# A change to a kernel

A Trainium2 kernel in raw Bass. Each change is traced through the code before it is run; then its result is given, and at the end why.

## The inputs

The reference program's inputs, by name, type and shape:

~~~text
x: float32 [12500, 128]
src: int32 [200000]
dst: int32 [200000]
edge_attr_4: float32 [200000, 4]
edge_weight: float32 [200000]
node_vec1: float32 [12500, 1]
L0_gnn_sc_ws: float32 [32, 32]
L0_gnn_sc_wv: float32 [32, 32]
L0_gnn_lin1_ws: float32 [32, 32]
L0_gnn_lin1_wv: float32 [32, 32]
L0_gnn_fc_w1: float32 [8, 64]
L0_gnn_fc_w2: float32 [64, 64]
L0_gnn_fc_w3: float32 [64, 128]
L0_gnn_lin2_ws: float32 [64, 32]
L0_gnn_lin2_wv: float32 [64, 32]
L0_gnn_alpha_w: float32 [64, 1]
~~~

## The kernel

This version passes the check below. Parts that the changes do not touch are left out, as marked.

~~~python
from contextlib import ExitStack
from dataclasses import dataclass
import numpy as np
import concourse.bass as bass
from concourse import mybir
F32 = mybir.dt.float32
I32 = mybir.dt.int32
ALU = mybir.AluOpType
ACT = mybir.ActivationFunctionType
AX_X = mybir.AxisListType.X
P = 128
NODES, DIM = 12500, 128
EDGES = 200000
# ... lines 14 to 16 left out
TILES = 6
GROUP = TILES * P
SLOTS = 4
QUAD = SLOTS * GROUP
ITERS = EDGES // QUAD
assert EDGES - ITERS * QUAD <= GROUP
SEGS = 16
SEG = QUAD // SEGS
UNIT = 2 * SEG
UNITS = QUAD // (2 * UNIT)
EDGES_PAD = (ITERS + 2) * QUAD
GROUPS = (ITERS + 1) * SLOTS
OFFSET = [u * GROUP for u in range(SLOTS)]
PAIRS = TILES // 2
META = 5 * TILES
# ... lines 32 to 34 left out
assert HALF_GROUP == UNIT == PAIRS * P
NO_NODE = 1 << 20
RING = 3
# ... lines 38 to 44 left out
assert STEPS % RING == 0 and (ITERS - 2 - STEPS) % RING == 0 and NB == 2 * REST
# ... lines 46 to 53 left out
assert EARLY0 + EARLY == ITERS - 1 and TAIL == 2 * NB + REST
LAST_ROWS = 112
assert PAIRS * LAST_ROWS >= EDGES - ITERS * QUAD and EDGES - ITERS * QUAD <= HALF_GROUP
# ... lines 57 to 64 left out
class Turn:
    i: object
    phase: int
    full: object
    def ahead(self, k):
        steps = self.phase + k
        return Turn(self.i + k, steps % RING, self.full + steps // RING)
def turn_of(i):
    return Turn(i, i % RING, i // RING)
def turn_in(t, first, k):
    start = turn_of(first)
    return Turn(RING * t + first, start.phase, t + start.full).ahead(k)
def at_least(eng, sem, value):
    if not isinstance(value, int) or value > 0:
        eng.wait_ge(sem, value)
def gnn_kernel(nc, x, src, dst, sh, dist, node_vec, sc_ws, sc_wv, lin1_ws, lin1_wv,
# ... lines 81 to 85 left out
    def node_rows(table, step):
        return table[bass.ds(step * (NB * P), NB * P), :].rearrange("(b p) d -> p b d", p=P)
# ... lines 88 to 99 left out
    def edges(i):
        return bass.ds(i * QUAD, QUAD)
    def src_rows(i):
        return src[edges(i)].rearrange("(u h p j) -> p (u h) j", u=SLOTS, h=HALVES, j=PAIRS)
    def by_halves(ap):
        return ap.rearrange("p u (h j) -> p (u h) j", h=HALVES)
    with ExitStack() as top:
# ... lines 107 to 134 left out
        src_ix = sb("src_ix", [P, RING, SLOTS, TILES], I32)
# ... lines 136 to 138 left out
        with ExitStack() as st:
            def s1(name, shape, dt=F32):
                return sb(name, shape, dt, st)
            def sem(name):
                return st.enter_context(nc.semaphore(name))
# ... lines 144 to 210 left out
            def first_block(eng, k):
                eng.dma_start(xq[:, 0, k], x[k * P:(k + 1) * P, :]).then_inc(first_block_in[k], 16)
            with nc.Block() as block:
                @block.sync
                def _(sp):
# ... lines 216 to 261 left out
                    sp.dma_start(by_halves(src_ix[:, 0]), src_rows(0)).then_inc(first_src, 16)
# ... lines 263 to 274 left out
                def _(pool):
                    def normalize(n):
                        pool.wait_ge(mean_ready, n + 1)
                        at_least(pool, transposed, n - 1)
# ... lines 279 to 300 left out
                def _(act):
# ... lines 302 to 311 left out
                    def evacuate(n):
                        act.wait_ge(lin_done, n + 1)
                        act.wait_ge(scale_set, n // 2 + 1)
                        at_least(act, lin_stored[n % OB], 16 * (n // OB))
# ... lines 316 to 341 left out
                def _(pe):
                    def turn(n):
                        if n <= STEPS:
                            pe.wait_ge(h_ready, n + 1)
                            at_least(pe, hT_ready, n - 1)
# ... lines 347 to 349 left out
                    def product(n):
                        pe.wait_ge(hT_ready, n + 1)
                        at_least(pe, evacuated, n - 1)
# ... lines 353 to 381 left out
                def _(dve):
                    def stats(n):
                        if n > 0:
                            dve.wait_ge(x_in[n % XB], 16 * (len(range(n % XB or XB, n, XB)) + (1 if n < STEPS else REST)))
                        at_least(dve, mean_ready, n - XB + 1)
# ... lines 387 to 519 left out
        with ExitStack() as st:
# ... lines 521 to 523 left out
            def sem(name):
                sems.append(st.enter_context(nc.semaphore(name)))
                return sems[-1]
            key_all = s2("key_all", [P, 2, GROUP])
            harm = s2("harm", [P, RING, SLOTS, 4 * TILES])
            key_of = s2("key_of", [P, RING, SLOTS, TILES])
            near_at_node = s2("near_at_node", [P, RING, SLOTS])
            lin_g = s2("lin_g", [P, SLOTS * TILES, DIM])
# ... lines 532 to 550 left out
            onehot = s2("onehot", [P, SLOTS, TILES, NEAR])
            lin_sh = s2("lin_sh", [P, TILES, 3, MUL])
            dot = s2("dot", [P, TILES, MUL])
            lin_sh0 = s2("lin_sh0", [P, 2, TILES, DIM])
            w_s = s2("w_s", [P, TILES, MUL])
            msg = s2("msg", [P, 2, TILES, MSG + 1])
            early_l2 = s2("early_l2", [P, NB // PAIR, PAIR, L2])
            early_pre = s2("early_pre", [P, NB])
            early_alpha = s2("early_alpha", [P, NB])
            early_gain = s2("early_gain", [P, NB])
            early_count = s2("early_count", [P, NB])
            early_inv = s2("early_inv", [P, NB])
            early_scale = s2("early_scale", [P, NB])
            early_rows = (x_in[:], rows_in[:], hT_in[:].rearrange("p (b d) -> p b d", d=DIM))
            ps_skip = st.enter_context(nc.psum_tensor("ps_skip", [P, NB * P], F32))
            ps_early = ps_skip[:, 0:PAIR * L2].rearrange("p (b c) -> p b c", c=L2)
            ps_h1 = st.enter_context(nc.psum_tensor("ps_h1", [P, 512], F32))
            ps_h2 = st.enter_context(nc.psum_tensor("ps_h2", [P, 512], F32))
            ps_w = st.enter_context(nc.psum_tensor("ps_w", [P, 8 * P], F32))
            ps_near = st.enter_context(nc.psum_tensor("ps_near", [P, 512], F32))
            ps_sums = st.enter_context(nc.psum_tensor("ps_sums", [P, 512], F32))
            ps_meta = st.enter_context(nc.psum_tensor("ps_meta", [P, 512], F32))
            ps_k, ps_quot = ps_meta[:, SLOTS * META:SLOTS * META + SEG], ps_meta[:, 512 - SEG:]
            assert SLOTS * META + 2 * SEG <= 512
            def last_group(i):
                return isinstance(i, int) and i == ITERS
            def sums_bank(i):
                return ps_h1 if last_group(i) else ps_sums
            def ps_nodes(i):
                return sums_bank(i)[:, 0:COLS]
            key_step = sem("key_step")
            early_turned, early_copied, early_done, early_kept = (
                sem("early_turned"), sem("early_copied"), sem("early_done"), sem("early_kept"))
            early_step, early_pre_ready, early_alpha_ready, early_gain_ready, early_ready = (
                sem("early_step"), sem("early_pre_ready"), sem("early_alpha_ready"), sem("early_gain_ready"), sem("early_ready"))
            early_in = [sem(f"early_in{c}") for c in range(RING)]
            rows_stored = sem("rows_stored")
            key_out = [sem(f"key_out{b}") for b in range(GB)]
            src_in = [sem(f"src_in{c}") for c in range(RING)]
            key_in = [sem(f"key_in{c}") for c in range(RING)]
            harm_in = [sem(f"harm_in{c}") for c in range(RING)]
            near_in = [sem(f"near_in{c}") for c in range(RING)]
            dist_landed = [sem(f"dist_landed{c}") for c in range(RING)]
            gathered = [sem(f"gathered{u}") for u in range(SLOTS)]
            far_step, blk_ready = sem("far_step"), sem("blk_ready")
            far_set = sem("far_set")
            square_ready, cut_ready, half_ready = sem("square_ready"), sem("cut_ready"), sem("half_ready")
            k_ready, frac_ready, sine_ready, rbf_ready = sem("k_ready"), sem("frac_ready"), sem("sine_ready"), sem("rbf_ready")
            h1_done, h1_ready, h2_done, h2_ready = sem("h1_done"), sem("h1_ready"), sem("h2_done"), sem("h2_ready")
            w_ready, w_read, msg_ready, sums_ready = sem("w_ready"), sem("w_read"), sem("msg_ready"), sem("sums_ready")
            onehot_ready, lin_sh_ready, dot_ready = sem("onehot_ready"), sem("lin_sh_ready"), sem("dot_ready")
            lin_sh0_ready, w_s_ready, o00_ready, o10_ready = (
                sem("lin_sh0_ready"), sem("w_s_ready"), sem("o00_ready"), sem("o10_ready"))
            lo_added, agg_ready, meta_ready = sem("lo_added"), sem("agg_ready"), sem("meta_ready")
            near_ready, near_copied = sem("near_ready"), sem("near_copied")
            recip_done, quot_ready = sem("recip_done"), sem("quot_ready")
            state_step, near_step, near_out, far_ready, harm_ready = sem("state_step"), sem("near_step"), sem("near_out"), sem("far_ready"), sem("harm_ready")
            x_landed, centered, rows_turned, hT_ready, sc_done, sc_scaled, skip_ready = (
                sem("x_landed"), sem("centered"), sem("rows_turned"), sem("hT_ready"), sem("sc_done"), sem("sc_scaled"), sem("skip_ready"))
            def w_part(i):
                return ps_w[:, 0:TILES * P].rearrange("p (t w c) -> p t w c", t=TILES, c=MUL)[:, :, i, :]
            def held(i):
                return slice(0, TILES, HALVES) if isinstance(i, int) and i == ITERS else slice(0, TILES)
            def landed(s, u):
                if isinstance(s.i, int) and s.i == ITERS:
                    return 16 * (TILES * ITERS + PAIRS)
                return 16 * (TILES * RING * s.full + TILES * (s.phase + 1))
            def wait_rows(eng, s, u):
                eng.wait_ge(gathered[u], landed(s, u))
            def slot_tiles(s, u):
                return lin_g[:, u * TILES:(u + 1) * TILES]
            def loads(s):
                return 16 * (s.full + 1)
            def src_loads(s):
                return 16 * (s.full + (1 if s.phase else 0))
            def ps_slot(u):
                return ps_meta[:, u * META:(u + 1) * META]
            def ps_key(u):
                return ps_slot(u)[:, 4 * TILES:]
            def harm_col(t):
                return 4 * (t % HALVES * PAIRS + t // HALVES)
            def sh_vec(u):
                in_psum = ps_slot(u)[:, 0:4 * TILES].rearrange("p (t m) -> p t m", m=4)
                return in_psum[:, :, 1:4].unsqueeze(3).to_broadcast([P, TILES, 3, MUL])
            def lin_s(s, u):
                return slot_tiles(s, u)[:, :, 0:MUL]
            def lin_v(s, u):
                return slot_tiles(s, u)[:, :, MUL:].rearrange("p t (m c) -> p t m c", m=3)
            REST_X = 16 * REST
            SKIP_STORES = 16 * (REST + STEPS)
            def skip_rows(i):
                return [(b, REST_ROWS[b]) for b in range(REST)] if isinstance(i, int) else [(b, P) for b in range(NB)]
            def skip_block(i, b):
                return STEPS * NB + b if isinstance(i, int) else i * NB + (b - NB)
            KEY_STEPS = HALVES
            NEAR_FIRST, NEAR_PER = GB + 3, 2
            NEAR_STEPS = [NEAR_FIRST + NEAR_PER * (b + 1) for b in range(GB)]
            def early_block(n, b):
                return agg[:, bass.ds((n * NB + b) * COLS, COLS)]
            def early_pairs(n, k):
                return n * (NB // PAIR) + k
            def message(u):
                m = msg[:, u % 2]
                vec = m[:, :, 2 * MUL:MSG].rearrange("p t (m o c) -> p t m o c", m=3, o=2)
                return m[:, :, 0:MUL], m[:, :, MUL:2 * MUL], vec[:, :, :, 0, :], vec[:, :, :, 1, :]
            def spread_m(ap):
                return ap.unsqueeze(2).to_broadcast([P, TILES, 3, MUL])
            assert [s.num for s in sems] == list(range(sems[0].num, sems[0].num + len(sems)))
            with nc.Fori(0, passes):
                nc.sync.sem_clear(range(sems[0].num, sems[0].num + len(sems)))
                nc.all_engine_barrier()
                with nc.Block() as block:
                    @block.sync
                    def _(sp):
                        def load_src(s):
                            sp.dma_start(by_halves(src_ix[:, s.phase]), src_rows(s.i)).then_inc(src_in[s.phase], 16)
                        def load_harm(s):
                            sp.dma_start(harm[:, s.phase].rearrange("p u (h k) -> p (u h) k", h=HALVES),
                                         sh[edges(s.i), :].rearrange("(u h p j) m -> p (u h) (j m)", u=SLOTS, h=HALVES, j=PAIRS)).then_inc(harm_in[s.phase], 16)
                        def load_key(s):
                            sp.dma_start(key_of[:, s.phase], key_table[edges(s.i)].rearrange("(u p t) -> p u t", u=SLOTS, t=TILES)).then_inc(key_in[s.phase], 16)
                        def load_near(s):
                            sp.dma_start(near_at_node[:, s.phase], near_table[bass.ds(s.i * (SLOTS * P), SLOTS * P)].rearrange("(u p) -> p u", p=P),
                                         allow_slow_non_contiguous=True).then_inc(near_in[s.phase], 16)
                        def load_dist(s):
                            part = dist[edges(s.i)].rearrange("(s c) -> s c", c=SEG)
                            sp.dma_start(dist_in[:, s.phase], part.unsqueeze(1).to_broadcast([SEGS, RBF, SEG])).then_inc(dist_landed[s.phase], 16)
# ... lines 678 to 682 left out
                        def store_skip(i):
                            sp.wait_ge(skip_ready, i + 1)
                            if isinstance(i, int):
# ... lines 686 to 689 left out
                        def load_early(s):
                            n = s.i - EARLY0
                            sp.wait_ge(rows_stored, SKIP_STORES + (0 if isinstance(n, int) and n == 0 else 16 * (n - 1)))
                            sp.dma_start(early_rows[s.phase], node_rows(skip_table, n)).then_inc(early_in[s.phase], 16)
                        def store_early(s):
                            n = s.i - EARLY0
                            sp.wait_ge(early_ready, early_pairs(n, NB // PAIR))
                            sp.dma_start(node_rows(out, n), early_rows[s.phase]).then_inc(rows_stored, 16)
# ... lines 698 to 711 left out
                        load_key(turn_of(0))
                        load_near(turn_of(0))
                        load_dist(turn_of(1))
                        for b in range(1, GB):
                            store_keys(b)
                        sp.wait_ge(near_out, 16 * GB)
                        for b in range(1, GB):
                            sp.wait_ge(key_out[b], 16)
                        load_key(turn_of(1))
                        load_near(turn_of(1))
                        load_harm(turn_of(1))
                        load_dist(turn_of(2))
                        def body(s, share=False, early=False, store=False):
                            if share and not isinstance(s.i, int):
                                sp.wait_ge(rows_stored, REST_X + 16 * (s.i - 1))
                                load_step(s.i - 1)
                            if early:
                                load_early(s)
                            at_least(sp, msg_ready, s.i * SLOTS)
                            load_src(s.ahead(2))
                            sp.wait_ge(quot_ready, s.i + 1)
                            load_dist(s.ahead(3))
                            load_harm(s.ahead(2))
                            load_key(s.ahead(2))
                            load_near(s.ahead(2))
                            if share:
                                store_skip(s.i)
                            if store:
                                store_early(s.ahead(-1))
                        body(turn_of(0), share=True)
                        with sp.Fori(0, STEPS // RING) as t:
                            for k in range(RING):
                                body(turn_in(t, 1, k), share=True)
                        with sp.Fori(0, PLAIN // RING) as t:
                            for k in range(RING):
                                body(turn_in(t, 1 + STEPS, k))
                        for i in range(1 + STEPS + PLAIN, EARLY0):
                            body(turn_of(i))
                        body(turn_of(EARLY0), early=True)
                        with sp.Fori(0, (EARLY - 1) // RING) as t:
                            for k in range(RING):
                                body(turn_in(t, EARLY0 + 1, k), early=True, store=True)
                        store_early(turn_of(EARLY0 + EARLY - 1))
                        sp.wait_ge(gathered[0], landed(turn_of(ITERS), 0))
                        sp.wait_ge(gathered[SLOTS - 1], landed(turn_of(ITERS - 1), SLOTS - 1))
                        sp.wait_ge(src_in[0], src_loads(turn_of(RING * (ITERS // RING))))
                        load_src(turn_of(0))
                        for c in range(RING):
                            last = turn_of(ITERS - (ITERS - c) % RING)
                            sp.wait_ge(src_in[c], src_loads(last) + (0 if c else 16))
                            sp.wait_ge(key_in[c], loads(last))
                            sp.wait_ge(harm_in[c], loads(last))
                            sp.wait_ge(near_in[c], loads(last))
                            sp.wait_ge(dist_landed[c], loads(turn_of(ITERS + 1 - (ITERS + 1 - c) % RING)))
                        sp.wait_ge(x_landed, REST_X + 16 * STEPS)
                        for c in range(RING):
                            sp.wait_ge(early_in[c], 16 * len(range(c, EARLY, RING)))
                        sp.wait_ge(rows_stored, SKIP_STORES + 16 * EARLY)
                    @block.gpsimd
                    def _(pool):
                        def gather(s, u, first=False):
                            if not first:
                                if u == 0:
                                    pool.wait_ge(src_in[s.phase], src_loads(s))
                                pool.wait_ge(near_ready, s.i * SLOTS + u - SLOTS + 1)
                                pool.nop(nofuse=True)
                            rows = slice(0, LAST_ROWS if isinstance(s.i, int) and s.i == ITERS else P)
                            tiles = range(TILES)[held(s.i)]
                            for k, t in enumerate(tiles):
                                if not first and k == 2:
                                    pool.wait_ge(h2_done, s.i * SLOTS + u)
                                    pool.nop(nofuse=True)
                                if not first and k == 4:
                                    pool.wait_ge(sums_ready, s.i * SLOTS + u - SLOTS + 1)
                                    pool.nop(nofuse=True)
                                col = t % HALVES * PAIRS + t // HALVES
                                pool.indirect_dma_start(
                                    slot_tiles(s, u)[rows, t, :], None, lin_table,
                                    bass.IndirectOffsetOnAxis(ap=src_ix[rows, s.phase, u, col:col + 1], axis=0)).then_inc(gathered[u], 16)
                        for b in range(OB):
                            pool.wait_ge(lin_stored[b], 16 * (len(range(b, STEPS, OB)) + (REST if b == STEPS % OB else 0)))
                        for u in range(SLOTS):
                            gather(turn_of(0), u, first=True)
                        with pool.Fori(0, (ITERS - 2) // RING) as t:
                            for k in range(RING):
                                for u in range(SLOTS):
                                    gather(turn_in(t, 1, k), u)
                        for u in range(SLOTS):
                            gather(turn_of(ITERS - 1), u)
                        gather(turn_of(ITERS), 0)
                        for u in range(SLOTS):
                            pool.wait_ge(gathered[u], landed(turn_of(ITERS if u == 0 else ITERS - 1), u))
                        pool.dma_reset()
                    @block.tensor
                    def _(pe):
                        def layer1(i, k):
                            i, k = i + k // UNITS, k % UNITS
                            if k == 0:
                                pe.wait_ge(rbf_ready, i + 1)
                            at_least(pe, h1_ready, i * UNITS + k)
                            rows = slice(k * 4 * RBF, (k + 1) * 4 * RBF)
                            for part in range(2):
                                mm = pe.matmul(ps_h1[:, part * SEG:(part + 1) * SEG], w1[rows, 2 * k + part, :], rbf[rows, :],
                                               start=True, stop=True)
                            mm.then_inc(h1_done, 1)
                        def layer2(i, k, first=False):
                            i, k = i + k // UNITS, k % UNITS
                            if first:
                                pe.wait_ge(h1_ready, k + 1)
                            at_least(pe, h2_ready, i * UNITS + k)
                            pe.matmul(ps_h2[:, 0:UNIT], w2[:], h1[:, k % 2, :], start=True, stop=True).then_inc(h2_done, 1)
                        def layer3(i, u):
                            i, u = i + u // SLOTS, u % SLOTS
                            if isinstance(i, int) and (i == ITERS or (i == 0 and u == 0)):
                                pe.wait_ge(h2_ready, i * UNITS + u + 1)
                            at_least(pe, w_read, i * SLOTS + u)
                            cols = h2[:, u % 2, :].rearrange("p (c j) -> p j c", j=PAIRS)
                            for j in range(PAIRS):
                                mm = pe.matmul(ps_w[:, 2 * j * P:(2 * j + 2) * P], cols[:, j, :], w3[:], start=True, stop=True)
                            mm.then_inc(w_ready, 1)
                        def near_layer(i, u):
                            n = i * SLOTS + u
                            pe.wait_ge(msg_ready, n + 1)
                            if isinstance(i, int) and i == ITERS:
                                pe.wait_ge(near_copied, n)
                            for j in range(PAIRS):
                                for half in range(1 if isinstance(i, int) and i == ITERS else HALVES):
                                    t = j * HALVES + half
                                    mm = pe.matmul(ps_near[half * NEAR:(half + 1) * NEAR, 0:MSG + 1], onehot[:, u, t, :], msg[:, u % 2, t, :],
                                                   start=(j == 0), stop=(j == PAIRS - 1))
                            mm.then_inc(near_ready, 1)
                        def segment_sum(i, u):
                            n = i * SLOTS + u
                            pe.wait_ge(near_copied, n + 1)
                            if not last_group(i):
                                pe.wait_ge(agg_ready, n + 1)
                            pe.matmul(ps_nodes(i), far_hot[:, u, :], near_sums[:, u % 2, :], start=True, stop=True).then_inc(sums_ready, 1)
                        def turn_early(n, k):
                            if isinstance(n, int) and n == 0 and k == 0:
# ... lines 851 to 863 left out
                        def turn_rows(i):
                            pe.wait_ge(centered, i + 1)
                            at_least(pe, skip_ready, i)
# ... lines 867 to 880 left out
                        def body(i, share=False, early=False, finish=False, last=False):
                            for u in range(SLOTS):
# ... lines 883 to 891 left out
                                elif not isinstance(i, int) or i > 0:
                                    segment_sum(i - 1, SLOTS - 1)
                                near_layer(i, u)
                                if share and u == 1:
                                    skip_layer(i)
                                if finish and u == 0:
                                    apply_early(i - 1 - EARLY0, 1)
                                if early and u == 1:
                                    turn_early(i - EARLY0, 0)
                                if early and u == 2:
                                    apply_early(i - EARLY0, 0)
                                if early and u == 3:
                                    turn_early(i - EARLY0, 1)
                        body(0, share=True)
                        with pe.Fori(1, STEPS + 1) as i:
                            body(i, share=True)
                        with pe.Fori(STEPS + 1, EARLY0) as i:
                            body(i)
                        for i in range(EARLY0, EARLY0 + EARLY):
                            body(i, early=True, finish=i > EARLY0)
                        body(ITERS - 1, finish=True, last=True)
                        segment_sum(ITERS - 1, SLOTS - 1)
                        near_layer(ITERS, 0)
                        segment_sum(ITERS, 0)
                    @block.scalar
                    def _(act):
                        def distances(s):
                            act.wait_ge(dist_landed[s.phase], loads(s))
                            at_least(act, quot_ready, s.i)
                            act.activation(far[:], dist_in[:, s.phase], ACT.Abs, scale=float(1 / SPAN)).then_inc(far_step, 1)
                        def sines(i):
                            act.wait_ge(frac_ready, i + 1)
                            act.activation(frac[:], frac[:], ACT.Sin, scale=TURN).then_inc(sine_ready, 1)
                            act.wait_ge(sine_ready, i + 1)
                            act.activation(frac[:, 1, :], frac[:, 1, :], ACT.Square).then_inc(square_ready, 1)
                        def silu1(i, k):
                            i, k = i + k // UNITS, k % UNITS
                            act.wait_ge(h1_done, i * UNITS + k + 1)
                            act.activation(h1[:, k % 2, :], ps_h1[:, 0:UNIT], ACT.Silu,
                                           scale=float(RBF ** -0.5)).then_inc(h1_ready, 1)
                        def silu2(i, k):
                            i, k = i + k // UNITS, k % UNITS
# ... lines 934 to 950 stand in the diff
                            act.activation(near_sums[:, u % 2, :], ps_near[:, 0:MSG + 1], ACT.Copy).then_inc(near_copied, 1)
                        def center(i):
                            act.wait_ge(x_landed, REST_X + 16 * i)
                            for b, rows in skip_rows(i):
                                last = act.activation(rows_in[0:rows, b, :], x_in[0:rows, b, :], ACT.Relu, bias=minus_mean[0:rows, bass.ds(skip_block(i, b), 1)])
                            last.then_inc(centered, 1)
                        def copy_rows(i):
                            act.wait_ge(rows_turned, i + 1)
                            blk, rows = skip_rows(i)[-1]
                            act.activation(hT_in[:, 0:blk * P + rows], ps_skip[:, 0:blk * P + rows], ACT.Copy).then_inc(hT_ready, 1)
                        def scale_sc(i):
                            act.wait_ge(sc_done, i + 1)
                            for b, rows in skip_rows(i):
                                last = act.activation(ps_skip[0:rows, b * P:(b + 1) * P], ps_skip[0:rows, b * P:(b + 1) * P], ACT.Copy,
                                                      scale=row_scale[0:rows, bass.ds(skip_block(i, b), 1)])
                            last.then_inc(sc_scaled, 1)
                        def copy_early(n, k):
                            act.wait_ge(early_turned, early_pairs(n, k) + 1)
                            act.activation(sumT[:], ps_skip[:], ACT.Copy).then_inc(early_copied, 1)
                        def keep_early(n, k):
                            act.wait_ge(early_done, early_pairs(n, k) + 1)
                            if not isinstance(n, int) or n > 0:
                                act.wait_ge(early_ready, early_pairs(n, k) - 1)
                            act.activation(early_l2[:, k], ps_early, ACT.Copy).then_inc(early_kept, 1)
                        def early_tanh(n, k):
                            cols = slice(PAIR * k, PAIR * (k + 1))
                            act.wait_ge(early_pre_ready, early_pairs(n, k) + 1)
                            act.activation(early_alpha[:, cols], early_pre[:, cols], ACT.Tanh).then_inc(early_alpha_ready, 1)
                        distances(turn_of(0))
                        sines(0)
                        silu1(0, 0)
                        silu1(0, 1)
                        silu2(0, 0)
                        silu1(0, 2)
# ... lines 985 to 991 stand in the diff
                            for u in range(SLOTS):
                                if u == 0:
                                    sines(i + 1)
                                if u == 1 and not last:
                                    distances(s.ahead(2))
                                if share and u == 1:
                                    copy_rows(i)
                                if share and u == 2:
                                    scale_sc(i)
                                if finish and u == 0:
                                    copy_early(n - 1, 1)
                                if finish and u == 1:
                                    keep_early(n - 1, 1)
                                if early and u == 2:
                                    copy_early(n, 0)
                                if early and u == 3:
                                    keep_early(n, 0)
# ... lines 1009 to 1019 stand in the diff
                                if finish and u == 0:
                                    early_tanh(n - 1, 0)
                                if finish and u == 2:
                                    early_tanh(n - 1, 1)
                        body(turn_of(0), share=True)
                        with act.Fori(0, STEPS // RING) as t:
                            for k in range(RING):
                                body(turn_in(t, 1, k), share=True)
                        with act.Fori(0, PLAIN // RING) as t:
                            for k in range(RING):
                                body(turn_in(t, 1 + STEPS, k))
                        for i in range(1 + STEPS + PLAIN, EARLY0):
                            body(turn_of(i))
                        body(turn_of(EARLY0), early=True)
                        with act.Fori(0, (EARLY - 1) // RING) as t:
                            for k in range(RING):
                                body(turn_in(t, EARLY0 + 1, k), early=True, finish=True)
                        body(turn_of(ITERS - 1), finish=True, last=True)
                    @block.vector
                    def _(dve):
                        def advance():
                            dve.tensor_scalar(near_at[:], near_at[:], float(NEAR), None, ALU.add).then_inc(state_step, 1)
                            dve.wait_ge(state_step, 1)
                            dve.tensor_tensor(wrap[:], near_at[:], near_end[:], ALU.is_ge).then_inc(state_step, 1)
                            dve.wait_ge(state_step, 2)
                            dve.tensor_tensor(back[:], wrap[:], near_end[:], ALU.mult).then_inc(state_step, 1)
                            dve.scalar_tensor_tensor(out=win_at[:], in0=wrap[:], scalar=float(P), in1=win_at[:], op0=ALU.mult, op1=ALU.add).then_inc(state_step, 1)
                            dve.tensor_scalar(blk_f[:], blk_f[:], wrap[0:1, 0:1], None, ALU.add).then_inc(state_step, 1)
                            dve.wait_ge(state_step, 5)
                            dve.tensor_tensor(near_at[:], near_at[:], back[:], ALU.subtract).then_inc(state_step, 1)
                            dve.tensor_scalar(win_lo[:], least[:], win_at[:, 0:1], None, ALU.add).then_inc(state_step, 1)
                            dve.tensor_scalar(blk_i[:], blk_f[:], float(NBLK - 1), None, ALU.min).then_inc(blk_ready, 1)
                            dve.wait_ge(state_step, 7)
                            dve.tensor_scalar(win_hi[:], win_lo[:], float(P), None, ALU.add).then_inc(state_step, 1)
                            dve.tensor_scalar(near_lo[:], near0[:], near_at[:, 0:1], -1.0, ALU.add, ALU.add).then_inc(state_step, 1)
                            dve.wait_ge(state_step, 9)
                            for b in range(GB):
                                dve.tensor_tensor(near_node[:, b, :].rearrange("p (h r) -> p h r", h=HALVES),
                                                  iota1[:, 0:NEAR].unsqueeze(1).to_broadcast([P, HALVES, NEAR]),
                                                  near_lo[:, b, :].unsqueeze(2).to_broadcast([P, HALVES, NEAR]), ALU.add).then_inc(near_step, 1)
# ... lines 1060 to 1065 left out
                        def keys(b):
                            n = group_blocks()[b][1]
                            part = near_key[0:n, b, :]
                            dve.wait_ge(near_step, NEAR_FIRST + NEAR_PER * b)
                            dve.scalar_tensor_tensor(out=part, in0=near_node[0:n, b, :], scalar=win_hi[0:n, b:b + 1], in1=part,
                                                     op0=ALU.is_lt, op1=ALU.mult).then_inc(near_step, 1)
                            dve.wait_ge(near_step, NEAR_FIRST + NEAR_PER * b + 1)
                            dve.scalar_tensor_tensor(out=part, in0=near_node[0:n, b, :], scalar=win_lo[0:n, b:b + 1], in1=part,
# ... lines 1074 to 1081 left out
                        def quotient(s):
                            i = s.i
                            at_least(dve, rbf_ready, i)
# ... lines 1085 to 1088 left out
                            dve.scalar_tensor_tensor(out=ps_quot, in0=dist_in[:, s.phase], scalar=CUTOFF, in1=ps_quot,
# ... lines 1090 to 1093 left out
                        def fractions(i):
# ... lines 1095 to 1098 left out
                            at_least(dve, rbf_ready, i)
# ... lines 1100 to 1103 left out
                            at_least(dve, square_ready, i)
# ... lines 1105 to 1108 left out
                        def basis(i):
# ... lines 1110 to 1113 left out
                            at_least(dve, h1_done, i * UNITS)
                            dve.wait_ge(cut_ready, i + 1)
                            dve.tensor_tensor(rbf[:], frac[:, 0, :], ps_quot, ALU.mult).then_inc(rbf_ready, 1)
                        def products(s, u):
                            s, u = s.ahead(u // SLOTS), u % SLOTS
                            i = s.i
                            if u == 0:
                                dve.wait_ge(harm_in[s.phase], loads(s))
                                dve.wait_ge(key_in[s.phase], loads(s))
                                dve.wait_ge(near_in[s.phase], loads(s))
                            dve.tensor_copy(ps_slot(u)[:, 0:4 * TILES].rearrange("p (j h m) -> p j h m", j=PAIRS, h=HALVES),
                                            harm[:, s.phase, u].rearrange("p (h j m) -> p j h m", h=HALVES, j=PAIRS)).then_inc(harm_ready, 1)
                            dve.tensor_copy(ps_key(u), key_of[:, s.phase, u]).then_inc(meta_ready, 1)
                            wait_rows(dve, s, u)
                            h = held(i)
                            dve.wait_ge(harm_ready, i * SLOTS + u + 1)
                            dve.tensor_tensor(lin_sh[:, h], lin_v(s, u)[:, h], sh_vec(u)[:, h], ALU.mult).then_inc(lin_sh_ready, 1)
                        def columns(s, u):
# ... lines 1132 to 1134 left out
                            h = held(i)
                            far = dve.tensor_scalar(far_hot[:, u, :], iota1[:], near_at_node[:, s.phase, u:u + 1], None, ALU.is_equal)
                            if isinstance(i, int) and i == ITERS:
# ... lines 1138 to 1142 left out
                            dve.tensor_tensor(onehot[:, u, h], iota1[:, 0:NEAR].unsqueeze(1).to_broadcast([P, TILES, NEAR])[:, h],
                                              ps_key(u).unsqueeze(2).to_broadcast([P, TILES, NEAR])[:, h], ALU.is_equal)
                            dve.wait_ge(lin_sh_ready, n + 1)
                            dve.tensor_reduce(dot[:, h], lin_sh[:, h].rearrange("p t m c -> p t c m"), AX_X, ALU.add).then_inc(dot_ready, 1)
                        def late(s, u):
# ... lines 1148 to 1151 left out
                            h = held(i)
                            scaled = lin_sh0[:, u % 2]
                            dve.wait_ge(w_ready, n + 1)
                            dve.wait_ge(lin_sh0_ready, n + 1)
                            at_least(dve, near_ready, n - 1)
# ... lines 1157 to 1161 left out
                            dve.scalar_tensor_tensor(out=o11[:, h], in0=dot[:, h], scalar=float(3 ** -0.5), in1=w_part(3)[:, h],
                                                     op0=ALU.mult, op1=ALU.mult).then_inc(w_read, 1)
                            dve.wait_ge(w_s_ready, n + 1)
                            dve.tensor_tensor(o01[:, h], spread_m(w_s[:])[:, h], sh_vec(u)[:, h], ALU.mult).then_inc(msg_ready, 1)
                        def early_scales(n):
                            counts = agg[:, bass.ds(n * (NB * COLS), NB * COLS)].rearrange("p (b c) -> p b c", c=COLS)[:, :, COUNT]
# ... lines 1168 to 1171 left out
                            dve.tensor_tensor(early_scale[:], early_inv[:], attr_lin2[:, bass.ds(n * NB, NB)], ALU.mult).then_inc(early_step, 1)
# ... lines 1173 to 1178 left out
                        def finish_early(s, k):
# ... lines 1180 to 1183 left out
                            if k == 0:
                                dve.wait_ge(early_in[s.phase], 16 * (s.full - EARLY0 // RING + 1))
                            dve.wait_ge(early_gain_ready, early_pairs(n, k) + 1)
                            for b in range(PAIR):
                                rows = early_rows[s.phase][:, PAIR * k + b, :]
# ... lines 1189 to 1191 left out
                        def skip_sum(i):
                            dve.wait_ge(sc_scaled, i + 1)
                            for b, rows in skip_rows(i) if isinstance(i, int) else ():
                                last = dve.tensor_tensor(x_in[0:rows, b, :], ps_skip[0:rows, b * P:(b + 1) * P], x_in[0:rows, b, :], ALU.add)
                            if not isinstance(i, int):
                                last = dve.tensor_tensor(x_in[:].rearrange("p b d -> p (b d)"), ps_skip[:], x_in[:].rearrange("p b d -> p (b d)"), ALU.add)
                            last.then_inc(skip_ready, 1)
                        def accumulate(i, u):
                            n = i * SLOTS + u
                            g = i * SLOTS + OFFSET[u] // GROUP
                            blk = dve.value_load(blk_i[0:1, bass.ds(g, 1)], min_val=0, max_val=NBLK - 1)
                            dve.wait_ge(sums_ready, n + 1)
                            dve.wait_ge(agg_ready, n + 1)
                            for k, (part, added) in enumerate(((at_lo, lo_added), (at_hi, agg_ready))):
                                rows = agg[:, bass.ds(blk * COLS + k * COLS, COLS)]
                                dve.scalar_tensor_tensor(out=rows, in0=ps_nodes(i), scalar=part[:, bass.ds(g, 1)],
# ... lines 1208 to 1221 left out
                        def body(s, share=False, early=False, finish=False, last=False):
                            i = s.i
                            n = i - EARLY0
                            for u in range(SLOTS):
                                if u > 1:
                                    accumulate(i, u - 2)
                                elif not isinstance(i, int) or i > 0:
# ... lines 1229 to 1262 left out
                        body(turn_of(ITERS - 1), finish=True, last=True)
                        accumulate(ITERS - 1, SLOTS - 2)
                        accumulate(ITERS - 1, SLOTS - 1)
                        accumulate(ITERS, 0)
# ... lines 1267 to 1269 left out
            def sem(name):
                return st.enter_context(nc.semaphore(name))
# ... lines 1272 to 1362 left out
def kernel(x, src, dst, edge_attr_4, edge_weight, node_vec1, L0_gnn_sc_ws, L0_gnn_sc_wv, L0_gnn_lin1_ws, L0_gnn_lin1_wv,
# ... lines 1364 to 1366 left out
    def padded(a, n, fill):
        a = np.ascontiguousarray(a)
        return np.concatenate([a, np.full((n - a.shape[0],) + a.shape[1:], fill, a.dtype)])
# ... lines 1370 to 1385 left out
~~~

## The check

Each version is built for the chip and then run in the instruction-level simulator with its race detector on. The run must end, and the outputs must be finite and agree with the reference within bounds. A version can fail by a data race, a semaphore race, a deadlock, NaN or inf, wrong values, a read of memory that it has not written, or a refusal by the build. The simulator fills memory that was never written with NaN and refuses most reads of bytes that still belong to an earlier tile.

## Change 1, to the kernel above

~~~diff
--- before.py
+++ after.py
@@ -934,17 +934,24 @@
                             act.wait_ge(h2_done, i * UNITS + k + 1)
                             act.activation(h2[:, k % 2, :], ps_h2[:, 0:UNIT], ACT.Silu,
                                            scale=float(HID ** -0.5)).then_inc(h2_ready, 1)
-                        def scale_lin(s, u):
+                        def scale_lin(s, u, part):
                             s, u = s.ahead(u // SLOTS), u % SLOTS
                             n = s.i * SLOTS + u
-                            wait_rows(act, s, u)
-                            if u == 0:
-                                act.wait_ge(harm_in[s.phase], loads(s))
-                            at_least(act, w_read, n - 1)
-                            for j in range(TILES)[held(s.i)]:
+                            tiles = range(TILES)[held(s.i)]
+                            if part == 0:
+                                act.wait_ge(gathered[u], landed(s, u) - (0 if last_group(s.i) else 16 * PAIRS))
+                                if u == 0:
+                                    act.wait_ge(harm_in[s.phase], loads(s))
+                                at_least(act, w_read, n - 1)
+                                tiles = tiles[:PAIRS]
+                            else:
+                                wait_rows(act, s, u)
+                                tiles = tiles[PAIRS:]
+                            for j in tiles:
                                 last = act.activation(lin_sh0[:, u % 2, j, :], slot_tiles(s, u)[:, j, :], ACT.Copy,
                                                       scale=harm[:, s.phase, u, harm_col(j):harm_col(j) + 1])
-                            last.then_inc(lin_sh0_ready, 1)
+                            if part == 1 or last_group(s.i):
+                                last.then_inc(lin_sh0_ready, 1)
                         def copy_near(i, u):
                             n = i * SLOTS + u
                             act.wait_ge(near_ready, n + 1)
@@ -985,7 +992,8 @@
                         silu2(0, 1)
                         distances(turn_of(1))
                         for u in range(2):
-                            scale_lin(turn_of(0), u)
+                            for part in range(2):
+                                scale_lin(turn_of(0), u, part)
                         def body(s, share=False, early=False, finish=False, last=False):
                             i = s.i
                             n = i - EARLY0
@@ -1009,11 +1017,12 @@
                                 if not last or u + 3 <= SLOTS:
                                     silu1(i, u + 3)
                                 if not last or u + 2 <= SLOTS:
+                                    scale_lin(s, u + 2, 0)
                                     silu2(i, u + 2)
                                 if share and u == 0:
                                     center(i)
-                                if not last or u + 2 <= SLOTS:
-                                    scale_lin(s, u + 2)
+                                if not last or u + 2 < SLOTS:
+                                    scale_lin(s, u + 2, 1)
                                 copy_near(i, u)
                                 if last and u == SLOTS - 1:
                                     copy_near(ITERS, 0)
~~~

### Trace

**Step 1. Hunks in order.**
- Hunk 1 gives `scale_lin` a `part` argument. Part 0 waits on `gathered[u]` at `landed(s, u) - 16 * PAIRS`, except for the last group, then on `harm_in` and `w_read`, and scales the first three tiles. Part 1 does `wait_rows` and scales the rest. `lin_sh0_ready` is incremented once per group. Buffers: `lin_g`, `lin_sh0`, `harm`. No PSUM bank, shape or allocation changes.
- Hunk 2: the prologue calls both parts for u = 0, 1.
- Hunk 3: in `body`, part 0 moves ahead of `silu2(i, u + 2)`. Part 1 stays where the old call stood, with the guard `u + 2 < SLOTS` on the last turn.

**Step 2. Constants and tile sets.** TILES is 6 and PAIRS is 3. GROUP is 768 and QUAD is 3072, so ITERS is 200000 // 3072 = 65. SLOTS is 4, and UNITS is 4 because UNIT is 384. For ordinary groups `range(6)[:3]` is 0, 1, 2 and `[3:]` is 3, 4, 5. For group 65, `held` gives 0, 2, 4, and `[:PAIRS]` keeps all three. Every tile that the old loop wrote is still written, under the same index `lin_sh0[:, u % 2, j, :]`.

**Step 3. Does the last group count right?** In the last body `s.i` is the int 64. At u = 2, part 0 runs with `u + 2` = 4, so `s.ahead(1)` gives turn 65, slot 0, and `last_group` is true. It waits for the full `landed`, 16 * (6 * 65 + 3) = 6288: 65 groups of six gathers plus three. The increment follows under `or last_group(s.i)`. Part 1 is skipped because 4 < 4 is false, so an empty loop never meets an unassigned `last`. At u = 0 and 1 both parts run for slots 2 and 3. One increment per group holds throughout, so `dve.wait_ge(lin_sh0_ready, n + 1)` keeps its meaning.

**Step 4. Can the moved part 0 block the engine?** Call the group m = 4i + u + 2. Part 0 needs three gathers' worth of count. `gather` issues k = 0, 1 after `near_ready` reaches m - 3, and k = 2, 3 after `pool.wait_ge(h2_done, s.i * SLOTS + u)`, that is h2_done >= m. That is `layer2` of units 0 to m - 1, which waits on `h2_ready` m - 1, that is `silu2` up to m - 2; the scalar queue has issued `silu2` up to m - 1 before part 0(m). `near_ready` m - 3 needs the near layer of group m - 4, earlier still. `at_least(act, w_read, n - 1)` needs `late` of group m - 2, whose `w_ready` comes from `layer3(m - 2)`. The printed waits do not tie that to `silu2(m)`. The PE's interleaving in lines 883 to 891 is left out, so its placing cannot be read; the printed waits show no cycle.

**Step 5. Write hazards on `lin_sh0` and `harm`.** Part 0 keeps the `w_read` wait, and part 1 follows it on the same strict FIFO queue. The `w_read` value n - 1 means `late(n - 2)` has incremented; that is the prior user of `lin_sh0[:, u % 2]`, and its `w_read` increment sits on the o11 product, as before. Part 1 writes the same half-buffer later, so it needs no second wait. `harm_in` is waited in part 0 before any harm column is read. Both closed.

**Step 6. Does the partial wait name the tiles it reads?** The increments: each of the six indirect DMAs of a slot carries `.then_inc(gathered[u], 16)`. They all count into one semaphore. Part 0 reads `slot_tiles(s, u)[:, j, :]` for j = 0, 1, 2, so it needs DMAs k = 0, 1, 2 of that slot to have landed.

First trip, turn 0, slot 0: `landed` is 16 * 6 * 1 = 96, so the wait is 48. `gather(turn_of(0), u, first=True)` skips every wait, so all six DMAs of slot 0 are issued back to back. 48 is three full increments, but which three? The Trainium skill's DMA page states that a DMA spreads over up to 16 engines, each posting its own +1, and warns that when DMAs in flight share one semaphore, a wait at an intermediate multiple can pass on a later DMA's early engine completions before the earlier one has landed. It asks for one semaphore per in-flight slot.

So 48 can be met with DMA 2 at 12 of 16 and DMA 3 at 4, for example. Nothing else in part 0 separates them.

**Step 7. Do the waits inside `gather` restore the order later?** Middle trip, turn 5, slot 2: `landed` is 16 * 6 * 6 = 576 and the new wait is 528. Earlier turns contribute exactly 480, and those have landed: `near_ready` gates the reissue, and `products` before it did `wait_rows`. So 48 must come from this turn's six.

k = 4 and 5 are held by `pool.wait_ge(sums_ready, s.i * SLOTS + u - SLOTS + 1)`, that is sums_ready >= 19. Does that prove k = 0 to 2 landed? No: it speaks of group 18's segment sum, not of this turn's DMAs. Nor does anything lie between k = 2 and k = 3: the waits are at k == 2 and k == 4 only, so tiles 2 and 3 are issued together, and both can be in flight at the 48 threshold. Holding 4 and 5 would not help even if it always held.

**Step 8. Does the queue order the completions?** All six are issued from GpSimd, in order. The Trainium skill says that two DMAs through the same engine are not ordered in their writes, and nothing orders them across the 16 engines; only the full increment shows that data has landed. The semaphore write is strongly ordered per engine, yet one engine may run ahead of another, so the sum of 48 stays ambiguous. The old code took only `wait_rows`, the full total of everything issued on that semaphore at that point, which has one meaning. The new wait has several.

**Step 9. Consequence and remaining places.** The activation on tile 2 can read `lin_g` rows still being written, an unordered access as well as an ambiguous wait. Part 1 waits for the full count, so its tiles are safe. The prologue's slot 1 repeats the same 48-of-96 pattern. Operand legality is unchanged: the same SBUF activation with a [P, 1] scale.

**Step 10. Weighing.** The one fault is the partial threshold on `gathered[u]`. It is present at the first prologue call and again in every ordinary group. It appears first as a wait that different DMAs' increments can satisfy; the data race on `lin_g` is its consequence, ranked second. Deadlock has little support, and values would likely be right in a run that happens to complete in order. The forecast is a semaphore race at the first part 0 wait.

Verdict before the run: it fails with a semaphore race (chance of passing: 12 in 100).

### Result

The version failed with a semaphore race.

~~~text
SemaphoreRace: Activation (I-4938) waits for semaphore $183 gathered0 >= 48, which can be met by Pool (I-1833) (incremented it to 16), Pool (I-1836) (incremented it to 32), Pool (I-1839) (incremented it to 48) and also by Pool (I-1842) (incremented it to 64), Pool (I-1845) (incremented it to 80), Pool (I-1848) (incremented it to 96): on hardware the wait may pass after either.
~~~

## Trying a fix

Step 6 found it: the wait for gathered0 >= 48 is its partial wait in the first prologue call. Pool I-1833, I-1836 and I-1839 are the three wanted gathers. I-1842, I-1845 and I-1848 are tiles 3 to 5. Each half needs its own semaphore.

~~~diff
--- before.py
+++ after.py
@@ -593,4 +593,5 @@
             dist_landed = [sem(f"dist_landed{c}") for c in range(RING)]
             gathered = [sem(f"gathered{u}") for u in range(SLOTS)]
+            head_in = [sem(f"head_in{u}") for u in range(SLOTS)]
             far_step, blk_ready = sem("far_step"), sem("blk_ready")
             far_set = sem("far_set")
@@ -614,7 +615,10 @@
             def landed(s, u):
                 if isinstance(s.i, int) and s.i == ITERS:
-                    return 16 * (TILES * ITERS + PAIRS)
-                return 16 * (TILES * RING * s.full + TILES * (s.phase + 1))
+                    return 16 * PAIRS * ITERS
+                return head_landed(s)
+            def head_landed(s):
+                return 16 * (PAIRS * RING * s.full + PAIRS * (s.phase + 1))
             def wait_rows(eng, s, u):
+                eng.wait_ge(head_in[u], head_landed(s))
                 eng.wait_ge(gathered[u], landed(s, u))
             def slot_tiles(s, u):
@@ -753,6 +757,6 @@
                                 body(turn_in(t, EARLY0 + 1, k), early=True, store=True)
                         store_early(turn_of(EARLY0 + EARLY - 1))
-                        sp.wait_ge(gathered[0], landed(turn_of(ITERS), 0))
-                        sp.wait_ge(gathered[SLOTS - 1], landed(turn_of(ITERS - 1), SLOTS - 1))
+                        wait_rows(sp, turn_of(ITERS), 0)
+                        wait_rows(sp, turn_of(ITERS - 1), SLOTS - 1)
                         sp.wait_ge(src_in[0], src_loads(turn_of(RING * (ITERS // RING))))
                         load_src(turn_of(0))
@@ -788,5 +792,5 @@
                                 pool.indirect_dma_start(
                                     slot_tiles(s, u)[rows, t, :], None, lin_table,
-                                    bass.IndirectOffsetOnAxis(ap=src_ix[rows, s.phase, u, col:col + 1], axis=0)).then_inc(gathered[u], 16)
+                                    bass.IndirectOffsetOnAxis(ap=src_ix[rows, s.phase, u, col:col + 1], axis=0)).then_inc((head_in if k < PAIRS else gathered)[u], 16)
                         for b in range(OB):
                             pool.wait_ge(lin_stored[b], 16 * (len(range(b, STEPS, OB)) + (REST if b == STEPS % OB else 0)))
@@ -801,5 +805,5 @@
                         gather(turn_of(ITERS), 0)
                         for u in range(SLOTS):
-                            pool.wait_ge(gathered[u], landed(turn_of(ITERS if u == 0 else ITERS - 1), u))
+                            wait_rows(pool, turn_of(ITERS if u == 0 else ITERS - 1), u)
                         pool.dma_reset()
                     @block.tensor
@@ -940,5 +944,5 @@
                             tiles = range(TILES)[held(s.i)]
                             if part == 0:
-                                act.wait_ge(gathered[u], landed(s, u) - (0 if last_group(s.i) else 16 * PAIRS))
+                                act.wait_ge(head_in[u], head_landed(s))
                                 if u == 0:
                                     act.wait_ge(harm_in[s.phase], loads(s))
~~~

Part 0 now waits for the full total of `head_in[u]`; the next turn's gathers follow through `near_ready`. The last group gives 3168 on the head and leaves `gathered` at 3120. `wait_rows` covers both halves for every full consumer. Risks are four more semaphores against the 256 on the core, of which some are reserved, a left-out use of `gathered`, and the moved `w_read` wait meeting the unseen PE order. None looks likely. Chance of passing: 84 in 100.

The patched version passed the check.

The pass confirms the split in the simulator; the patched version was not run on a chip. It cures the fault and keeps part 0 ahead of `silu2`. It gives up nothing the change set out to do. Part 1 waits on `head_in[u]` a second time, and the last group's `gathered[0]` wait asks only for a total already reached; both are redundant. That no left-out line needs `gathered` as a full count was a guess. No hunk was tested alone.

## Why change 1 failed

The rule is that a wait at part of the increments in flight on one semaphore does not name the DMAs that have landed. The Trainium skill's DMA page gives the ground: each DMA's engines post their increments independently. Before the change, the printed waits on `gathered` asked for full `landed` totals, which every DMA issued so far on that semaphore had to complete. A chip could be harmed too: the page reports stale bytes measured on trn2 with such sharing, and the activation could read `lin_g` rows not yet written.

The trace in hindsight. Step 6 decided it; steps 7 and 8 rightly found nothing that restores the order.

Step 8's "The old code took only `wait_rows`" holds for `scale_lin` and `products`, but not for the whole kernel: the sync and gpsimd blocks also waited on `gathered` directly, though at full `landed` totals.

Step 4 left open the PE order in left-out lines, and step 5's account of `late` rests partly on left-out lines. The patched version's pass supports the moved order in the simulator, and settles nothing about the chip. The race on `lin_g` that step 10 ranked second follows from the same threshold, and was not reported in the patched version.

To carry over. When a change makes a consumer wait for part of a batch of DMAs that share one semaphore, check whether other DMAs of the batch can be in flight at that value; if so, give the part a semaphore of its own, waited at its full total, or hold the other DMAs back until the part has landed or the wait has passed.
